# A change to a kernel

A Trainium2 kernel in raw Bass. Each change is traced through the code before it is run; then its result is given, and at the end why.

## The inputs

From the reference program:

~~~python
kernel_name = 'mk_gnn_preln_d1_gnn_r8_a41c92'
~~~

The reference program's inputs, by name, type and shape:

~~~text
x: float32 [12500, 64]
src: int32 [200000]
dst: int32 [200000]
edge_type_64: int32 [200000]
edge_weight1: float32 [200000, 1]
L0_gnn_basis: float32 [64, 64, 64]
L0_gnn_comp: float32 [64, 64]
L0_gnn_bias: float32 [64]
L0_gnn_res_w: float32 [64, 64]
L0_gnn_res_b: float32 [64]
L0_gnn_gamma: float32 [64]
L0_gnn_beta: float32 [64]
~~~

## The kernel

This version passes the check below. Parts that the changes do not touch are left out, as marked.

~~~python
import math
from contextlib import ExitStack
import concourse.bass as bass
from concourse import mybir
F32 = mybir.dt.float32
I32 = mybir.dt.int32
BF16 = mybir.dt.bfloat16
ALU = mybir.AluOpType
ACT = mybir.ActivationFunctionType
AX = mybir.AxisListType.X
P = 128
BANK = 512
LN_EPS = 1e-5
BN_EPS = 1e-5
GT = 8
GE = GT * P
CLS = 8
NZB = 4
ZT = 4
NZS = 4
NY = 26
NOH = 15
LNT = 14
HEAD = 512
HC = 4
HB = 8
NRING = 8
HEAD_ENDS = (209, 296, 362, 418, 467, HEAD)
HEAD_NODES = (5, 6, 7, 8, 9, 9)
SUM_NODES = 256
HALF = 32
NABS = 8
NHOH = 4
REL_STEP = 1
WIN_BLOCK = 12
WINS = (64, 72, 80, 88, 96, 108, 116, 124, 134, 142, 152)
WIN = max(WINS)
DONE_GROUP, DONE_NODES, DONE_STEP = 176, 9216, 5
def rgcn_kernel(nc, x, src, dst, etype, weight, basis, comp, bias, res_w, res_b, gamma, beta, out):
    N, F = x.shape
    E = src.shape[0]
    R = comp.shape[0]
    NT = math.ceil(N / P)
    LAST = N - (NT - 1) * P
    NQ = NT // 2
    NCH = math.ceil(NT * P / BANK)
    NCLS = R // CLS
    NG = math.ceil(E / GE)
    LE = E - (NG - 1) * GE
    NTILES = math.ceil(E / P)
    HG = HEAD // GT
    NGZ = NG - HG
    GA, GB = math.ceil(NGZ / 2), NGZ // 2
    EH = HEAD * P
    HR = HEAD // HC
    NHB = HEAD // HB
    NHK = len(HEAD_ENDS)
    NZT = NTILES - HEAD
    NLN = NT // LNT
    assert NLN + 2 == F // CLS + 1 and NT % 2 == 0 and NT % LNT == 0 and CLS * F == BANK and F == 64 and R == 2 * HALF
    assert 64 < GB <= GA <= P and HEAD % GT == 0 and HEAD % HB == 0 and HR <= P and len(WINS) * WIN_BLOCK == NGZ
    units = [(g, range(GT)) for g in range(NGZ - 1)] + [(NGZ - 1, range(NZT - (NGZ - 1) * GT))]
    seq = [(HEAD + g * GT + i, u, k, len(tiles)) for u, (g, tiles) in enumerate(units) for k, i in enumerate(tiles)]
    assert len(seq) == NZT
    unit_end = [n for n, (_, _, k, size) in enumerate(seq) if k == size - 1]
    def window(u):
        return WINS[u // WIN_BLOCK]
    chunk_of = [sum(t >= end for end in HEAD_ENDS) for t in range(HEAD)]
    chunk_from = (0,) + HEAD_ENDS[:-1]
    METAS = ["key", "lo", "hi", ("idx", 0), ("rel", 0), ("wgt", 0), ("idx", 1), ("rel", 1), ("wgt", 1), "hstats", "zstats"]
    METAS_AT = 4
    HKEYS_AT, ZROWS_AT = 2, 3
    EPI = 2 * BANK
    NEPI = math.ceil(NT * P / EPI)
    EPI_EARLY = DONE_NODES // EPI
    epi_width = [min(BANK, NT * P // 2 - n * BANK) for n in range(NEPI)]
# ... lines 77 to 79 left out
    DUMP = NT * P
    ROWS = DUMP + P
# ... lines 82 to 90 left out
    HEAD_FROM, HEAD_UNTIL = 4, unit_end[done_unit] - 2 * NOH
# ... lines 92 to 99 left out
    table = nc.dram_tensor("z_table", [NCLS * N * CLS, F], F32)
    accd = nc.dram_tensor("acc_rows", [ROWS, F], F32)
    hd = nc.dram_tensor("head_rows", [NHB, P, HB * F], F32)
    wd = nc.dram_tensor("w_full", [P, HALF * F], F32)
    with ExitStack() as ctx:
        def sb(name, shape, dt=F32):
            return ctx.enter_context(nc.sbuf_tensor(name, shape, dt))
        def sem(name):
            return ctx.enter_context(nc.semaphore(name))
        ARENA = NT * P + SUM_NODES + 16
        NCLEAR, NSC = math.ceil(ARENA / 2048), SUM_NODES * HALF // 2048
        acc = sb("acc", [P, ARENA])
# ... lines 112 to 114 left out
        dst_i, src_i, ety_i = (zr_i[:, k] for k in range(3))
# ... lines 116 to 123 left out
        def rest(size):
            free[0] += size
            assert free[0] <= NCH * BANK
            return rflat[:, free[0] - size:free[0]]
        hs = rest(2 * HB * F).rearrange("p (b i f) -> p b i f", b=2, f=F)
        hsq = rest(HB * F).rearrange("p (i f) -> p i f", f=F)
        wf = rest(HALF * F).rearrange("p (r f) -> p r f", f=F)
        ab = rest(NABS * 2 * F).rearrange("p (s a f) -> p s a f", s=NABS, f=F)
        hoh = rest(NHOH * max(HEAD_NODES) * HALF).rearrange("p (s n) -> p s n", s=NHOH)
        wp = sb("wp", [P, 3, R + 1, F], BF16)
        shared = sb("shared", [P, max(NY * F + NOH * WIN, 4 * BANK + 2 * LNT * F)])
        rem = shared[:, 0:2 * BANK].rearrange("p (s n) -> p s n", s=2)
        sq = shared[:, 2 * BANK:2 * BANK + 2 * LNT * F].rearrange("p (s t f) -> p s t f", s=2, f=F)
        xdup = shared[:, 2 * BANK + 2 * LNT * F:4 * BANK + 2 * LNT * F].rearrange("p (s t a f) -> p s t a f", s=2, a=2, f=F)
        base_h, span_h = (acc[0:1, k * HEAD:(k + 1) * HEAD] for k in range(2))
        ys = shared[:, 0:NY * F].rearrange("p (s f) -> p s f", f=F)
        oh = shared[:, NY * F:NY * F + NOH * WIN].rearrange("p (s n) -> p s n", n=WIN)
        gdstb, geq, gjunk = (shared[:, k * P:(k + 1) * P] for k in range(3))
        x2l = sb("x2l", [F, BANK], BF16)
        zst = sb("zst", [P, NZS, ZT, BANK])
        zflat = zst[:, :, :, :].rearrange("p s t n -> p (s t n)")
        wcopy = zst[:, NZS - 1, :, :].rearrange("p t n -> p (t n)").rearrange("p (r f) -> p r f", f=F)
        xo = zflat[:, 0:NT * F].rearrange("p (t f) -> p t f", f=F)
        sacc = zflat[:, 0:SUM_NODES * HALF]
        mom = sb("mom", [P, 4, NT])
        idx_all = sb("idx_all", [P, NG * GT], I32)
        rel_all = sb("rel_all", [P, NG * GT])
        wgt_all = sb("wgt_all", [P, NG * GT])
        hi_all = sb("hi_all", [P, HEAD])
        hsrc_i, hsrc_f = idx_all[:, HEAD:HEAD + HC * P], idx_all[:, HEAD:HEAD + HC * P].bitcast(F32)
        hmod_i = idx_all[:, HEAD + HC * P:HEAD + 2 * HC * P]
        hmask_f = hmod_i.bitcast(F32)
        hkey_f, hdst_i = rel_all[:, HEAD:HEAD + HC * P], rel_all[:, HEAD:HEAD + HC * P].bitcast(I32)
        hety_i = rel_all[:, HEAD + HC * P:HEAD + 2 * HC * P].bitcast(I32)
        hlo_f, hhi_f = (wgt_all[:, HEAD + k * HC * P:HEAD + (k + 1) * HC * P] for k in range(2))
        hspan = sb("hspan", [P, 2, HC])
        off_i = sb("off_i", [1, HEAD], I32)
        chunk_i = sb("chunk_i", [1, NHK], I32)
        chunk_f = sb("chunk_f", [1, NHK])
# ... lines 163 to 174 left out
        cols = sb("cols", [P, 4])
# ... lines 176 to 191 left out
        zps = ctx.enter_context(nc.psum_tensor("zps", [P, NZB, BANK], F32))
        aps = ctx.enter_context(nc.psum_tensor("aps", [P, 2, BANK], F32))
        mps = ctx.enter_context(nc.psum_tensor("mps", [P, 2, BANK], F32))
# ... lines 195 to 205 left out
        s_xo, s_xre = sem("s_xo"), sem("s_xre")
        s_zst = [sem(f"s_zst{k}") for k in range(NZS)]
        s_wcopy, s_wd, s_wf = sem("s_wcopy"), sem("s_wd"), sem("s_wf")
        s_hcast, s_hrow, s_hidx = sem("s_hcast"), sem("s_hrow"), sem("s_hidx")
        s_hg = [sem(f"s_hg{k}") for k in range(NRING)]
        s_hst = [sem(f"s_hst{k}") for k in range(NRING)]
        s_met, s_mt, s_me = sem("s_met"), sem("s_mt"), sem("s_me")
        s_flag = sem("s_flag")
        s_y = [sem(f"s_y{k}") for k in range(NY)]
        s_oh, s_agg, s_acc = sem("s_oh"), sem("s_agg"), sem("s_acc")
        s_hld = [sem(f"s_hld{k}") for k in range(2)]
        s_hc, s_hsq, s_hvar, s_hdev, s_hw, s_hrelu, s_hab = (
            sem(n) for n in ("s_hc", "s_hsq", "s_hvar", "s_hdev", "s_hw", "s_hrelu", "s_hab"))
        s_hoh, s_hagg, s_hadd, s_rel, s_flush, s_hout = (
            sem(n) for n in ("s_hoh", "s_hagg", "s_hadd", "s_rel", "s_flush", "s_hout"))
        s_dv, s_tail = sem("s_dv"), sem("s_tail")
        s_sum = sem("s_sum")
        s_g = {k: sem(f"s_g_{k}") for k in
               ("ld", "fix", "me", "zero", "clr", "bcast", "row", "idx", "y", "mul", "mm", "sum", "add", "back", "tp", "tc", "go")}
        s_e1, s_eh, s_ey, s_bst, s_st, s_sc, s_o, s_oc, s_out = (
            sem(n) for n in ("s_e1", "s_eh", "s_ey", "s_bst", "s_st", "s_sc", "s_o", "s_oc", "s_out"))
        s_cols = sem("s_cols")
        AHEAD = 2
# ... lines 229 to 256 left out
        def bank_of(job):
            return zps[:, at[job] % NZB, :]
        NST = NCLS // ZT
        STORES = [(t, h) for t in range(NT) for h in range(NST)]
        zview = table[:, :].rearrange("(n r) f -> n (r f)", r=R)
        def head_due(n):
            return max(0, min(NHB, int((62 + 3.05 * n - 34) / (1.28 * HB))))
        def evac_done_of_store(n):
            return 1 + ZT * (n + 1)
        def table_landed(e):
            for k in range(NZS):
                e.wait_ge(s_zst[k], 16 * len(range(k, len(STORES), NZS)))
        def head_stored(e):
            for k in range(NRING):
                e.wait_ge(s_hst[k], 16 * len(range(k, NHB, NRING)))
        def fast_path_flag(e):
            e.wait_ge(s_flag, 1)
            return e.value_load(flag_i[0:1, 0:1], min_val=0, max_val=1)
        block = ctx.enter_context(nc.Block())
        @block.sync
        def _(e):
            xv = x[0:(NT - 1) * P, :].rearrange("(t p) f -> p t f", p=P)
            for c in range(NLN):
                t0, t1 = c * LNT, min((c + 1) * LNT, NT - 1)
                e.dma_start(xr[:, t0:t1, :], xv[:, t0:t1, :]).then_inc(s_x[c], 16)
            e.wait_ge(s_pad, 1)
            e.dma_start(xr[0:LAST, NT - 1, :], x[(NT - 1) * P:N, :]).then_inc(s_x[NLN - 1], 16)
            e.wait_ge(s_pad, 2)
            for arr, to in ((dst, dst_i), (src, src_i), (etype, ety_i), (weight, wgt_f)):
                g1 = EH + GA * GE
                e.dma_start(to[0:GA, 0, :], arr[EH:g1].rearrange("(g n) -> g n", n=GE)).then_inc(s_zin, 16)
                e.dma_start(to[0:64, 1, :], arr[g1:g1 + 64 * GE].rearrange("(g n) -> g n", n=GE)).then_inc(s_zin, 16)
                e.dma_start(to[64:GB - 1, 1, :], arr[g1 + 64 * GE:(NG - 1) * GE].rearrange("(g n) -> g n", n=GE)).then_inc(s_zin, 16)
                e.dma_start(to[GB - 1:GB, 1, 0:LE], arr[E - LE:E].rearrange("(g n) -> g n", n=LE)).then_inc(s_zin, 16)
                if arr is not weight:
                    e.dma_start(to[GB - 1:GB, 1, LE:GE], arr[E - (GE - LE):E].rearrange("(g n) -> g n", n=GE - LE)).then_inc(s_zin, 16)
            def store_head(b):
                e.wait_ge(s_hg[b % NRING], 16 * HB * (b // NRING + 1))
                e.dma_start(hd[b, :, :], ring[:, b % NRING, :, :].rearrange("p i f -> p (i f)")).then_inc(s_hst[b % NRING], 16)
            stored = 0
            for n, (t, h) in enumerate(STORES):
                if n == 0:
                    e.wait_ge(s_wcopy, 2 * F // CLS)
                    e.dma_start(wd[:, :], wcopy.rearrange("p r f -> p (r f)")).then_inc(s_wd, 16)
                while stored < head_due(n):
# ... lines 302 to 305 left out
                e.dma_start(zview[t * P:t * P + rows, h * ZT * BANK:(h + 1) * ZT * BANK],
                            zst[0:rows, n % NZS, :, :].rearrange("p k n -> p (k n)")).then_inc(s_zst[n % NZS], 16)
            for b in range(stored, NHB):
                store_head(b)
            flag = fast_path_flag(e)
            with e.If(flag < 1):
                e.wait_ge(s_me, len(METAS))
                head_stored(e)
                whole = E // P
                for arr, to in ((src, idx_all), (dst, rel_all[:, :].bitcast(I32)), (etype, acc_i), (weight, wgt_all)):
                    e.dma_start(to[:, 0:whole], arr[0:whole * P].rearrange("(t p) -> p t", p=P),
                                allow_slow_non_contiguous=True).then_inc(s_g["ld"], 16)
                    e.dma_start(to[0:E - whole * P, whole:whole + 1], arr[whole * P:E].rearrange("(p t) -> p t", t=1)).then_inc(s_g["ld"], 16)
                    if arr is not weight:
                        e.dma_start(to[E - whole * P:P, whole:whole + 1],
# ... lines 321 to 325 left out
                for a, b in zip(cuts, cuts[1:]):
                    e.dma_start(av[:, a:b], zflat[:, 0:b - a]).then_inc(s_g["clr"], 16)
                e.wait_ge(s_g["add"], 16 * NTILES)
                e.wait_ge(s_g["clr"], 16 * (len(cuts) - 1))
                e.dma_start(xo, accd[0:NT * P, :].rearrange("(t p) f -> p t f", p=P)).then_inc(s_g["back"], 16)
                e.wait_ge(s_sum, 1)
            with e.Else():
                e.wait_ge(s_ez, emptied[s_ez])
                e.wait_ge(s_wd, 16)
                e.dma_start(wf.rearrange("p r f -> p (r f)"), wd[:, :]).then_inc(s_wf, 16)
                head_stored(e)
                for b in range(NHB):
                    if b >= 2:
                        e.wait_ge(s_hab, HB * (b - 1))
                    e.dma_start(hs[:, b % 2, :, :].rearrange("p i f -> p (i f)"), hd[b, :, :]).then_inc(s_hld[b % 2], 16)
                e.wait_ge(s_rel, NHK)
            table_landed(e)
            e.dma_start(xo[:, 0:NT - 1, :], xv).then_inc(s_xre, 16)
            e.dma_start(xo[0:LAST, NT - 1, :], x[(NT - 1) * P:N, :]).then_inc(s_xre, 16)
            ov = out[0:(NT - 1) * P, :].rearrange("(t p) f -> p t f", p=P)
            for n, t0 in enumerate(range(0, NT, 8)):
                t1 = min(t0 + 8, NT - 1)
                e.wait_ge(s_oc, n + 1)
                e.dma_start(ov[:, t0:t1, :], xo[:, t0:t1, :]).then_inc(s_out, 16)
# ... lines 350 to 352 left out
        def _(e):
            e.memset(ident[:, :], 0.0).then_inc(s_pc, 1)
            e.memset(stack2[:, :], 0.0).then_inc(s_pc, 1)
            e.memset(lower[:, :], 0.0).then_inc(s_pc, 1)
            e.memset(ones[:, :], 1.0)
            e.wait_ge(s_pc, 3)
            e.affine_select(out=ident[:, :], in_=ident[:, :], compare_op=ALU.not_equal, fill=1.0,
                            base=0, pattern=[[-1, P]], channel_multiplier=1).then_inc(s_cst, 1)
            e.affine_select(out=lower[:, :], in_=lower[:, :], compare_op=ALU.is_ge, fill=1.0,
                            base=0, pattern=[[1, P]], channel_multiplier=-1).then_inc(s_cst, 1)
            e.affine_select(out=stack2[:, :], in_=stack2[:, :], compare_op=ALU.not_equal, fill=1.0,
                            base=0, pattern=[[-1, F]], channel_multiplier=1).then_inc(s_pc, 1)
            e.wait_ge(s_pc, 4)
            e.affine_select(out=stack2[:, :], in_=stack2[:, :], compare_op=ALU.not_equal, fill=1.0,
                            base=-F, pattern=[[-1, F]], channel_multiplier=1).then_inc(s_cst, 1)
            e.iota(iota[:, :], [[1, max(HEAD_NODES) * HALF]], base=0, channel_multiplier=0,
                   allow_small_or_imprecise_dtypes=True).then_inc(s_cst, 1)
            e.iota(dumprow[:, :], [[1, 1]], base=DUMP, channel_multiplier=1,
                   allow_small_or_imprecise_dtypes=True).then_inc(s_cst, 1)
            e.wait_ge(s_hidx, 1)
            for t in range(HEAD):
                b, i = divmod(t, HB)
                if i == 0 and b >= NRING:
                    e.wait_ge(s_hst[b % NRING], 16 * (b // NRING))
                e.indirect_dma_start(out=ring[:, b % NRING, i, :], out_offset=None, in_=x,
                                     in_offset=bass.IndirectOffsetOnAxis(ap=idx_all[:, t:t + 1], axis=0)
                                     ).then_inc(s_hg[b % NRING], 16)
            flag = fast_path_flag(e)
            table_landed(e)
            with e.If(flag < 1):
                e.wait_ge(s_g["me"], 1)
                e.wait_ge(s_g["clr"], 16 * math.ceil(ROWS // P * F / 2048))
                with e.Fori(0, NTILES) as t:
                    e.tensor_copy(gidx[:, :], idx_all[:, bass.ds(t, 1)]).then_inc(s_g["idx"], 1)
                    e.wait_ge(s_g["idx"], t + 1)
                    e.sem_inc(s_g["go"], 1)
                    e.indirect_dma_start(out=gy[:, :], out_offset=None, in_=table[:, :],
                                         in_offset=bass.IndirectOffsetOnAxis(ap=gidx[:, :], axis=0)).then_inc(s_g["y"], 16)
                    e.wait_ge(s_g["sum"], t + 1)
                    e.sem_inc(s_g["go"], 1)
                    e.indirect_dma_start(out=accd[:, :], out_offset=bass.IndirectOffsetOnAxis(ap=gsidx[:, :], axis=0),
                                         in_=gsum[:, :], in_offset=None, compute_op=ALU.add).then_inc(s_g["add"], 16)
                    e.wait_ge(s_g["add"], t * 16 + 16)
            with e.Else():
                e.wait_ge(s_me, len(METAS))
                for t, (col, _, _, _) in enumerate(seq):
                    if t >= NY:
                        e.wait_ge(s_agg, t - NY + 1)
                    e.indirect_dma_start(out=ys[:, t % NY, :], out_offset=None, in_=table[:, :],
                                         in_offset=bass.IndirectOffsetOnAxis(ap=idx_all[:, col:col + 1], axis=0)
                                         ).then_inc(s_y[t % NY], 16)
        @block.scalar
        def _(e):
            def head_rows(arr):
                return arr[0:EH].rearrange("(p n) -> p n", p=HR)
            e.dma_start(hsrc_i[0:HR, :], head_rows(src)).then_inc(s_hsrc, 16)
            e.dma_start(comp_sb[:, :], comp).then_inc(s_small, 16)
            e.dma_start(resw_sb[:, 0:F], res_w).then_inc(s_small, 16)
            e.dma_start(resw_sb[:, F:2 * F], res_w).then_inc(s_small, 16)
            e.dma_start(basis_sb, basis).then_inc(s_basis, 16)
# ... lines 413 to 415 left out
            for k, v in enumerate((bias, res_b, gamma, beta)):
                for h in range(2):
                    e.dma_start(cols[h * F:(h + 1) * F, k:k + 1], v.rearrange("(f a) -> f a", a=1)).then_inc(s_cols, 16)
            def take(job, to, frm):
                e.wait_ge(s_pz, at[job] + 1)
                e.activation(to, frm, ACT.Copy).then_inc(s_ez, 1)
            def square(c):
                e.wait_ge(s_xc, c + 1)
                if c >= 2:
                    e.wait_ge(s_var, c - 1)
                e.activation(sq[:, c % 2, :, :], xr[:, c * LNT:(c + 1) * LNT, :], ACT.Square).then_inc(s_sq, 1)
            def deviation(c):
                e.wait_ge(s_var, c + 1)
                e.activation(mom[:, 3, c * LNT:(c + 1) * LNT], mom[:, 2, c * LNT:(c + 1) * LNT], ACT.Sqrt).then_inc(s_dev, 1)
            def first_part(n):
# ... lines 431 to 440 left out
                if kind == "w":
# ... lines 442 to 444 left out
                    e.activation(wcopy[F:P, :, o], frm[F:P, HALF:R], ACT.Copy).then_inc(s_wcopy, 1)
                e.activation(to, frm, ACT.Relu if kind == "x" else ACT.Copy).then_inc(s_p1, 1)
            def second_part(c):
                n = X0 + c
                w = min(BANK, NT * P - c * BANK)
                e.wait_ge(s_rem, n + 1)
                e.activation(xp[F:P, c, 0, 0:w], rem[F:P, n % 2, 0:w], ACT.Copy).then_inc(s_p2, 1)
            def products(c):
                for n in range(c * BANK // P * NST, min((c + 1) * BANK // P, NT) * NST):
                    t, h = STORES[n]
                    rows = LAST if t == NT - 1 else P
                    if n == NZS - 1:
                        e.wait_ge(s_wd, 16)
                    if n >= NZS:
                        e.wait_ge(s_zst[n % NZS], 16 * (n // NZS))
                    for i in range(ZT):
                        job = ("z", h * ZT + i, t)
                        take(job, zst[0:rows, n % NZS, i, :], bank_of(job)[0:rows, :])
# ... lines 463 to 475 left out
                        products(c - 2)
            second_part(NCH - 1)
            products(NCH - 2)
            products(NCH - 1)
            e.wait_ge(s_cols, 16 * 8)
            for n in range(NEPI):
                w = epi_width[n]
                e.wait_ge(s_pz, at["r", n] + 1)
                e.activation(res[:, n, 0:w], bank_of(("r", n))[:, 0:w], ACT.Relu, bias=cols[:, 1:2]).then_inc(s_ez, 1)
            flag = fast_path_flag(e)
            with e.If(flag >= 1):
                def clear(to):
                    w = to.shape[1]
                    return e.activation(to, ones[:, 0:1].broadcast_to([P, w]), ACT.Copy, scale=0.0)
                head_stored(e)
                e.wait_ge(s_me, len(METAS))
                for a in range(0, ARENA, 2048):
                    clear(acc[:, a:min(a + 2048, ARENA)]).then_inc(s_acc, 1)
                table_landed(e)
                for a in range(0, SUM_NODES * HALF, 2048):
                    clear(sacc[:, a:a + 2048]).then_inc(s_flush, 1)
                for kind, n, *_ in sums:
                    if kind == "centre":
                        e.wait_ge(s_hc, n + 1)
                        if n >= 1:
                            e.wait_ge(s_hvar, n)
                        e.activation(hsq[:, :, :], hs[:, n % 2, :, :], ACT.Square).then_inc(s_hsq, 1)
                        e.wait_ge(s_hsq, n + 1)
                        e.activation(hs[:, n % 2, :, :], hs[:, n % 2, :, :], ACT.Relu).then_inc(s_hrelu, 1)
                    elif kind == "spread":
                        e.wait_ge(s_hvar, n + 1)
                        e.activation(hm[:, n % 2, 2, :], hm[:, n % 2, 1, :], ACT.Sqrt).then_inc(s_hdev, 1)
                    elif kind == "factor":
                        e.wait_ge(s_hrelu, n + 1)
                        e.wait_ge(s_hw, n + 1)
                        for i in range(HB):
                            t = n * HB + i
                            if t >= NABS:
                                e.wait_ge(s_hagg, t - NABS + 1)
                            e.activation(ab[:, t % NABS, 0, :], hs[:, n % 2, i, :], ACT.Identity, scale=hw[:, n % 2, i, 0:1])
                            e.activation(ab[:, t % NABS, 1, :], hs[:, n % 2, i, :], ACT.Identity,
                                         scale=hw[:, n % 2, i, 1:2]).then_inc(s_hab, 1)
                    elif kind == "flush" and n + 1 < NHK:
                        e.wait_ge(s_rel, n + 1)
                        for a in range(0, SUM_NODES * HALF, 2048):
                            clear(sacc[:, a:a + 2048]).then_inc(s_flush, 1)
            for n, w in enumerate(epi_width):
                e.wait_ge(s_e1, n + 1)
                e.activation(acc[:, n * EPI:n * EPI + w], zps[:, n % NZB, 0:w], ACT.Relu, bias=cols[:, 0:1]).then_inc(s_eh, 1)
            e.wait_ge(s_st, 4)
            e.activation(bmv[:, 4:5], bmv[:, 3:4], ACT.Sqrt).then_inc(s_st, 1)
            e.wait_ge(s_st, 9)
            for n, w in enumerate(epi_width):
                y = acc[:, n * EPI:n * EPI + w]
                e.activation(y, y, ACT.Identity, scale=bmv[:, 6:7], bias=bmv[:, 8:9]).then_inc(s_sc, 1)
        @block.vector
        def _(e):
            steps = {s_dv: 0, s_tail: 0, s_g["fix"]: 0}
            def link(ins, s=s_dv):
                steps[s] += 1
                ins.then_inc(s, 1)
                e.wait_ge(s, steps[s])
# ... lines 538 to 541 left out
            def take_head(to_all):
                return e.tensor_copy(to_all[:, 0:HEAD].rearrange("p (g i) -> p i g", i=HC),
                                     mflat[:, 0:HC * P].rearrange("p (i g) -> p i g", i=HC)[:, :, 0:HR])
            def centre(c):
                t0, t1 = c * LNT, (c + 1) * LNT
                e.wait_ge(s_x[c], 32 if c == NLN - 1 else 16)
                link(e.tensor_reduce(mom[:, 0, t0:t1], xr[:, t0:t1, :], AX, ALU.add))
                link(e.tensor_scalar(mom[:, 1, t0:t1], mom[:, 0, t0:t1], 1.0 / F, None, ALU.mult))
                e.tensor_tensor(xr[:, t0:t1, :], xr[:, t0:t1, :],
                                mom[:, 1, t0:t1].unsqueeze(2).broadcast_to([P, LNT, F]), ALU.subtract).then_inc(s_xc, 1)
            def variance(c):
                t0, t1 = c * LNT, (c + 1) * LNT
                e.wait_ge(s_sq, c + 1)
                link(e.tensor_reduce(mom[:, 2, t0:t1], sq[:, c % 2, :, :], AX, ALU.add))
                e.tensor_scalar(mom[:, 2, t0:t1], mom[:, 2, t0:t1], 1.0 / F, LN_EPS, ALU.mult, ALU.add).then_inc(s_var, 1)
            def scale(c):
                t0, t1 = c * LNT, (c + 1) * LNT
                e.wait_ge(s_dev, c + 1)
                e.reciprocal(mom[:, 3, t0:t1], mom[:, 3, t0:t1]).then_inc(s_ln, 1)
            def duplicate(c):
                t0, t1 = c * BANK // P, min((c + 1) * BANK // P, NT)
                e.wait_ge(s_ln, math.ceil(t1 / LNT))
                if c >= 2:
                    e.wait_ge(s_pz, at["x", c - 2] + 1)
                e.tensor_tensor(xdup[:, c % 2, 0:t1 - t0, :, :],
                                xr[:, t0:t1, :].unsqueeze(2).broadcast_to([P, t1 - t0, 2, F]),
                                mom[:, 3, t0:t1].unsqueeze(2).unsqueeze(3).broadcast_to([P, t1 - t0, 2, F]),
                                ALU.mult).then_inc(s_dup, 1)
            def split(n):
                kind, *c = splits[n]
# ... lines 572 to 575 left out
                if kind != "x":
# ... lines 577 to 579 left out
                    else:
                        k, o0, o1 = slice(0, R), c[0] * CLS, (c[0] + 1) * CLS
                        frm = b.rearrange("p (o r) -> p r o", r=R)
                        r_all = rem[:, n % 2, :].rearrange("p (o r) -> p r o", r=R)
                    e.tensor_tensor(r_all, frm, wp[:, 0, k, o0:o1], ALU.subtract).then_inc(s_rem, 1)
                    if kind == "resw":
                        e.tensor_copy(wp[0:F, 2, k, o0:o1], wp[0:F, 0, k, o0:o1])
                    e.wait_ge(s_rem, n + 1)
                    link(e.tensor_copy(wp[:, 1, k, o0:o1], r_all))
                    e.tensor_tensor(wp[F:P, 2, k, o0:o1], r_all[F:P], wp[F:P, 1, k, o0:o1], ALU.subtract).then_inc(s_p2, 1)
                    e.sem_inc(s_ed, 1)
                else:
# ... lines 592 to 615 left out
            def stats_of_groups():
# ... lines 617 to 621 left out
                last.then_inc(s_me, 1)
                e.wait_ge(s_me, len(METAS))
                for k, w in enumerate(WINS):
                    at_k = 2 * NHK + k
# ... lines 626 to 629 left out
                e.scalar_tensor_tensor(out=flag_i[:, :], in0=flag_f[:, 1:2], scalar=0.0, in1=flag_f[:, 0:1],
                                       op0=ALU.is_le, op1=ALU.mult).then_inc(s_flag, 1)
            def tiles_of(a):
                return a[0:HR, :].rearrange("p (c n) -> p c n", c=HC)
            def base_of_tiles():
                return hspan[0:HR, 0, :].unsqueeze(2).broadcast_to([HR, HC, P])
            def keys_of_head():
                e.wait_ge(s_hin, 16 * 3)
                e.tensor_reduce(hspan[0:HR, 0, :], tiles_of(hdst_i), AX, ALU.min)
                link(e.tensor_reduce(hspan[0:HR, 1, :], tiles_of(hdst_i), AX, ALU.max))
                link(e.tensor_tensor(hspan[0:HR, 1, :], hspan[0:HR, 1, :], hspan[0:HR, 0, :], ALU.subtract))
                e.tensor_scalar(hmod_i[0:HR, :], hety_i[0:HR, :], HALF - 1, None, ALU.bitwise_and)
                link(e.tensor_tensor(tiles_of(hkey_f), tiles_of(hdst_i), base_of_tiles(), ALU.subtract))
                link(e.scalar_tensor_tensor(out=hkey_f[0:HR, :], in0=hkey_f[0:HR, :], scalar=float(HALF), in1=hmod_i[0:HR, :],
                                            op0=ALU.mult, op1=ALU.add))
                link(e.tensor_scalar(hmask_f[0:HR, :], hety_i[0:HR, :], float(HALF), None, ALU.is_ge))
                link(e.tensor_tensor(hhi_f[0:HR, :], hlo_f[0:HR, :], hmask_f[0:HR, :], ALU.mult))
                e.tensor_tensor(hlo_f[0:HR, :], hlo_f[0:HR, :], hhi_f[0:HR, :], ALU.subtract).then_inc(s_met, 1)
            def rows_of_table(ch, g):
                e.wait_ge(s_zin, 16 * 19)
                e.tensor_reduce(gstat[0:g, ch, 0:1], dst_i[0:g, ch, :], AX, ALU.min)
                link(e.tensor_reduce(gstat[0:g, ch, 1:2], dst_i[0:g, ch, :], AX, ALU.max))
                e.tensor_scalar(rel_f[0:g, ch, :], dst_i[0:g, ch, :], gstat[0:g, ch, 0:1], None, ALU.subtract)
                e.tensor_tensor(gstat[0:g, ch, 2:3], gstat[0:g, ch, 1:2], gstat[0:g, ch, 0:1], ALU.subtract)
                e.scalar_tensor_tensor(out=idx_f[0:g, ch, :], in0=src_i[0:g, ch, :], scalar=float(R),
                                       in1=ety_i[0:g, ch, :], op0=ALU.mult, op1=ALU.add).then_inc(s_met, 1)
            def take_meta(n):
                what = METAS[n]
                e.wait_ge(s_mt, n + 1)
                if what == "hstats":
                    stats_of_head()
                elif what == "zstats":
# ... lines 662 to 693 left out
            def moments(n):
                w = epi_width[n]
                y = acc[:, n * EPI:n * EPI + w]
                e.wait_ge(s_eh, n + 1)
                e.tensor_tensor(y, y, res[:, n, 0:w], ALU.add).then_inc(s_ey, 1)
                e.wait_ge(s_ey, n + 1)
                if n < NEPI - 1:
                    e.bn_stats(bst[:, n, :], y).then_inc(s_bst, 1)
                else:
                    e.bn_stats(bst[0:F, n, :], y[0:F, :])
                    e.bn_stats(bst[F:P, n, :], y[F:P, 0:w - (P - LAST)]).then_inc(s_bst, 1)
            flag = fast_path_flag(e)
            with e.If(flag < 1):
# ... lines 707 to 709 left out
                link(e.scalar_tensor_tensor(out=idx_all[:, 0:NTILES], in0=idx_all[:, 0:NTILES], scalar=float(R),
                                            in1=acc_i[:, 0:NTILES], op0=ALU.mult, op1=ALU.add), s_g["fix"])
                e.memset(acc[:, :], 0.0).then_inc(s_g["me"], 1)
                table_landed(e)
                e.memset(zflat[:, 0:2048], 0.0).then_inc(s_g["zero"], 1)
                e.wait_ge(s_g["me"], 1)
                with e.Fori(0, NTILES) as t:
                    e.tensor_copy(gdst[:, 0:1], rel_all[:, bass.ds(t, 1)])
                    e.tensor_copy(gdst[:, 1:2], wgt_all[:, bass.ds(t, 1)]).then_inc(s_g["mul"], 1)
                    e.wait_ge(s_g["mul"], t * 4 + 1)
                    e.tensor_scalar(gdstb[:, :], ones[:, :], gdst[:, 0:1], None, ALU.mult).then_inc(s_g["bcast"], 1)
                    e.wait_ge(s_g["row"], t + 1)
                    e.tensor_scalar(geq[:, :], mps[:, 0, 0:P], gdst[:, 0:1], None, ALU.is_equal).then_inc(s_g["mul"], 1)
                    e.tensor_tensor(gnum[:, 1:2], dumprow[:, :], gdst[:, 0:1], ALU.subtract)
                    e.wait_ge(s_g["mul"], t * 4 + 2)
                    e.scalar_tensor_tensor(out=gjunk[:, :], in0=geq[:, :], scalar=1.0, in1=lower[:, :],
                                           op0=ALU.mult, op1=ALU.mult, accum_out=gnum[:, 0:1]).then_inc(s_g["mul"], 1)
                    e.wait_ge(s_g["mul"], t * 4 + 3)
                    e.tensor_scalar(gnum[:, 2:3], gnum[:, 0:1], 0.0, None, ALU.is_gt).then_inc(s_g["mul"], 1)
                    e.wait_ge(s_g["mul"], t * 4 + 4)
                    e.wait_ge(s_g["idx"], t + 1)
                    e.scalar_tensor_tensor(out=gsidx[:, :], in0=gnum[:, 1:2], scalar=gnum[:, 2:3], in1=gdst[:, 0:1],
                                           op0=ALU.mult, op1=ALU.add)
                    e.wait_ge(s_g["y"], t * 16 + 16)
                    e.tensor_scalar(gyn[:, :], gy[:, :], gdst[:, 1:2], None, ALU.mult).then_inc(s_g["tc"], 1)
                    e.wait_ge(s_g["mm"], t + 1)
                    e.tensor_copy(gsum[:, :], mps[:, 1, 0:F]).then_inc(s_g["sum"], 1)
                for q in range(NQ):
                    e.wait_ge(s_g["tp"], q + 1)
                    e.tensor_copy(acc[0:F, 2 * q * P:(2 * q + 1) * P], aps[0:F, q % 2, 0:P])
                    e.tensor_copy(acc[F:P, (2 * q + 1) * P:(2 * q + 2) * P], aps[F:P, q % 2, 0:P]).then_inc(s_g["back"], 1)
                e.engine_nop().then_inc(s_sum, 1)
                for n in range(EPI_EARLY):
                    moments(n)
            with e.Else():
                regs = [[e.alloc_register(f"off{k}_{i}") for i in range(HB)] for k in range(2)]
                added = [0]
                def add_up(u):
                    added[0] += 1
                    base = e.value_load(base_i[0:1, u:u + 1], min_val=0, max_val=N - 1)
                    e.wait_ge(s_agg, unit_end[u] + 1)
                    e.wait_ge(s_acc, u + NCLEAR)
                    win = acc[:, bass.ds(base, window(u))]
                    e.tensor_tensor(win, win, aps[:, u % 2, 0:window(u)], ALU.add).then_inc(s_acc, 1)
                def add_head(t):
                    b, i = divmod(t, HB)
                    w = HEAD_NODES[chunk_of[t]] * HALF
                    off = e.snap(regs[b % 2][i], min_val=0, max_val=SUM_NODES * HALF - w)
                    e.wait_ge(s_hagg, t + 1)
                    e.wait_ge(s_hadd, t)
                    e.wait_ge(s_flush, NSC * (chunk_of[t] + 1))
                    win = sacc[:, bass.ds(off, w)]
                    e.tensor_tensor(win, win, mps[:, t % 2, 0:w], ALU.add).then_inc(s_hadd, 1)
                for kind, t, *_ in sums:
                    if kind == "tile":
                        col, u, k, size = seq[t]
                        w = window(u)
                        if t >= NOH:
                            e.wait_ge(s_agg, t - NOH + 1)
                        e.tensor_scalar(oh[:, t % NOH, 0:w], iota[:, 0:w], rel_all[:, col:col + 1], wgt_all[:, col:col + 1],
                                        ALU.is_equal, ALU.mult).then_inc(s_oh, 1)
                        if k == size - 1 and u >= 1:
                            add_up(u - 1)
# ... lines 773 to 847 left out
        def _(e):
            def transpose(to, frm, k):
                return e.matmul(to, lhsT=frm, rhs=ident[0:k, 0:k], is_transpose=True, start=True, stop=True)
            def bank(job):
                if at[job] >= NZB:
                    e.wait_ge(*nth[jobs[at[job] - NZB]])
                return bank_of(job)
            def head_tiles(frm):
                for i in range(HC):
                    last = transpose(mflat[:, i * P:i * P + HR], frm[0:HR, i * P:(i + 1) * P], HR)
                return last
# ... lines 859 to 874 left out
            def transposed_x(c):
                b = bank(("x", c))
                t0, t1 = c * BANK // P, min((c + 1) * BANK // P, NT)
                e.wait_ge(s_dup, c + 1)
                for t in range(t0, t1):
                    last = transpose(b[:, (t - t0) * P:(t - t0 + 1) * P],
                                     xdup[:, c % 2, t - t0, :, :].rearrange("p a f -> p (a f)"), P)
                last.then_inc(s_pz, 1)
            def three_parts(to, stationary, moving):
                for a, (px, pw) in enumerate(((0, 0), (0, 1), (1, 2))):
                    last = e.matmul(to, lhsT=stationary(px, pw), rhs=moving(px, pw), start=(a == 0), stop=(a == 2))
                return last
            def product(c, t):
                b = bank(("z", c, t))
                ch, n0 = divmod(t * P, BANK)
                if c == 0 and n0 == 0:
                    e.wait_ge(s_xo, ch + 1)
                    e.wait_ge(s_p2, X0 + ch + 1)
                three_parts(b, lambda px, pw: xp[:, ch, px, n0:n0 + P],
                            lambda px, pw: wp[:, pw, c * CLS:(c + 1) * CLS, :].rearrange("p r f -> p (r f)")).then_inc(s_pz, 1)
            def residual(c):
                b = bank(("r", c))
                for ch in range(2 * c, min(2 * c + 2, NCH)):
                    tiles = min(BANK, NT * P - ch * BANK) // P
                    for h in range(2):
                        last = three_parts(
                            b[h * F:(h + 1) * F, (ch - 2 * c) * 2 * P:(ch - 2 * c) * 2 * P + tiles // 2 * P],
                            lambda px, pw: wp[:, pw, R, :],
                            lambda px, pw: xp[:, ch, px, 0:tiles * P].rearrange("p (t a n) -> p t a n", a=2, n=P)[:, :, h, :])
                last.then_inc(s_pz, 1)
            def meta(n):
# ... lines 906 to 918 left out
                elif n < 3:
                    e.wait_ge(s_met, 1)
                    head_tiles({"key": hkey_f, "lo": hlo_f, "hi": hhi_f}[what]).then_inc(s_mt, 1)
                else:
                    frm, ch = {"idx": idx_f, "rel": rel_f, "wgt": wgt_f}[what[0]], what[1]
                    g = (GA, GB)[ch]
                    e.wait_ge(s_met, ch + 2)
                    for i in range(GT):
                        last = transpose(mflat[:, i * P:i * P + g], frm[0:g, ch, i * P:(i + 1) * P], g)
# ... lines 928 to 939 left out
            def sum_halves(n):
                if n == 0:
                    e.wait_ge(s_ez, emptied[s_ez])
                if n >= NZB:
                    e.wait_ge(s_eh, n - NZB + 1)
                w = epi_width[n]
                both = acc[:, n * EPI:n * EPI + 2 * w].rearrange("p (t a n) -> p t a n", a=2, n=P)
                for h in range(2):
                    last = e.matmul(zps[h * F:(h + 1) * F, n % NZB, 0:w], lhsT=stack2[:, :], rhs=both[:, :, h, :],
                                    start=True, stop=True)
                last.then_inc(s_e1, 1)
            flag = fast_path_flag(e)
            with e.If(flag < 1):
# ... lines 953 to 959 left out
                for q in range(NQ):
                    if q >= 2:
                        e.wait_ge(s_g["back"], 16 + q - 1)
                    transpose(aps[:, q % 2, 0:P], xo[:, 2 * q:2 * q + 2, :].rearrange("p t f -> p (t f)"), P).then_inc(s_g["tp"], 1)
                e.wait_ge(s_sum, 1)
                for n in range(EPI_EARLY):
                    sum_halves(n)
            with e.Else():
                by_relation = sacc.rearrange("p (n r) -> p r n", r=HALF)
                for kind, t, *r in sums:
                    if kind == "tile":
                        _, u, k, size = seq[t]
                        if k == 0 and u >= 2:
                            e.wait_ge(s_acc, u - 1 + NCLEAR)
                        e.wait_ge(s_y[t % NY], 16 * (t // NY + 1))
                        e.wait_ge(s_oh, t + 1)
                        h, w = (k % 2) * F, window(u)
                        e.matmul(aps[h:h + F, u % 2, 0:w], lhsT=ys[:, t % NY, :], rhs=oh[:, t % NOH, 0:w],
                                 start=(k < 2), stop=(k >= size - 2)).then_inc(s_agg, 1)
                        if t in epi_after:
                            if t == epi_after[0]:
                                e.wait_ge(s_acc, done_unit + 1 + NCLEAR)
                                e.wait_ge(s_hout, NHK)
                            sum_halves(epi_after.index(t))
                    elif kind == "head":
                        w = HEAD_NODES[chunk_of[t]] * HALF
                        e.wait_ge(s_hab, t + 1)
                        e.wait_ge(s_hoh, t + 1)
                        if t >= 2:
# ... lines 989 to 1008 left out
            for n, w in enumerate(epi_width):
                e.wait_ge(s_sc, n + 1)
                if n >= NZB:
                    e.wait_ge(s_oc, n - NZB + 1)
                for q in range(w // P):
                    last = transpose(zps[:, n % NZB, q * P:(q + 1) * P], acc[:, n * EPI + q * P:n * EPI + (q + 1) * P], P)
                last.then_inc(s_o, 1)
_INS = ["x", "src", "dst", "edge_type_64", "edge_weight1", "L0_gnn_basis", "L0_gnn_comp", "L0_gnn_bias",
        "L0_gnn_res_w", "L0_gnn_res_b", "L0_gnn_gamma", "L0_gnn_beta"]
def kernel(**inputs):
# ... lines 1019 to 1023 left out
    for name in _INS:
# ... lines 1025 to 1028 left out
        args.append(nc.dram_tensor(f"in_{name}", a.shape, mybir.dt.from_np(a.dtype), kind="ExternalInput").ap())
    shape = inputs["x"].shape
    args.append(nc.dram_tensor("out_x", shape, F32, kind="ExternalOutput").ap())
# ... lines 1032 to 1035 left out
~~~

## The check

Each version is built for the chip and then run in the instruction-level simulator with its race detector on. The run must end, and the outputs must be finite and agree with the reference within bounds. A version can fail by a data race, a semaphore race, a deadlock, NaN or inf, wrong values, a read of memory that it has not written, or a refusal by the build. The simulator fills memory that was never written with NaN and refuses most reads of bytes that still belong to an earlier tile.

## Change 1, to the kernel above

~~~diff
--- before.py
+++ after.py
@@ -36,6 +36,9 @@
 WINS = (64, 72, 80, 88, 96, 108, 116, 124, 134, 142, 152)
 WIN = max(WINS)
 DONE_GROUP, DONE_NODES, DONE_STEP = 176, 9216, 5
+REGS = 32
+SP_EVERY, SP_FIRST, NSP = 50, 58, 3
+ACT_BATCH, ACT_REST, ACT_EPI, ACT_TILES, NACT = 13, 64, 10, 9, 2
 def rgcn_kernel(nc, x, src, dst, etype, weight, basis, comp, bias, res_w, res_b, gamma, beta, out):
     N, F = x.shape
     E = src.shape[0]
@@ -63,6 +66,28 @@
     seq = [(HEAD + g * GT + i, u, k, len(tiles)) for u, (g, tiles) in enumerate(units) for k, i in enumerate(tiles)]
     assert len(seq) == NZT
     unit_end = [n for n, (_, _, k, size) in enumerate(seq) if k == size - 1]
+    act_tile_at = []
+    for a in range(ACT_TILES):
+        rows = (a + 1) * P
+        if rows <= ACT_BATCH * NHB:
+            act_tile_at.append(rows * (NZT * 0.82) / (ACT_BATCH * NHB) + 40)
+        else:
+            act_tile_at.append(NZT * 0.82 + (rows - ACT_BATCH * NHB) * 0.36 + 40)
+    owner, queue_at, nsp, nact = {}, 0, 0, 0
+    for u, (_, tiles) in enumerate(units):
+        queue_at += len(tiles)
+        if u >= len(units) - 2:
+            continue
+        if nact < ACT_TILES and queue_at >= act_tile_at[nact]:
+            owner[unit_end[u]] = ("act", nact)
+            nact += 1
+        elif queue_at >= SP_FIRST + SP_EVERY * nsp + nsp + nact:
+            owner[unit_end[u]] = ("sp", nsp)
+            nsp += 1
+    assert nact == ACT_TILES
+    tiles_of_queue = {q: [t for t in sorted(owner) if owner[t][0] == q] for q in ("sp", "act")}
+    pool_tiles = [t for t in range(NZT) if t not in owner]
+    pool_nth = {t: q for q, t in enumerate(pool_tiles)}
     def window(u):
         return WINS[u // WIN_BLOCK]
     chunk_of = [sum(t >= end for end in HEAD_ENDS) for t in range(HEAD)]
@@ -131,6 +156,9 @@
         ab = rest(NABS * 2 * F).rearrange("p (s a f) -> p s a f", s=NABS, f=F)
         hoh = rest(NHOH * max(HEAD_NODES) * HALF).rearrange("p (s n) -> p s n", s=NHOH)
         wp = sb("wp", [P, 3, R + 1, F], BF16)
+        fetched = wp[:, :, :, :].rearrange("p a r f -> p (a r f)").bitcast(F32)
+        sp_rows = fetched[:, 0:NSP * F].rearrange("p (s f) -> p s f", f=F)
+        act_rows = fetched[:, NSP * F:(NSP + NACT) * F].rearrange("p (s f) -> p s f", f=F)
         shared = sb("shared", [P, max(NY * F + NOH * WIN, 4 * BANK + 2 * LNT * F)])
         rem = shared[:, 0:2 * BANK].rearrange("p (s n) -> p s n", s=2)
         sq = shared[:, 2 * BANK:2 * BANK + 2 * LNT * F].rearrange("p (s t f) -> p s t f", s=2, f=F)
@@ -150,6 +178,7 @@
         rel_all = sb("rel_all", [P, NG * GT])
         wgt_all = sb("wgt_all", [P, NG * GT])
         hi_all = sb("hi_all", [P, HEAD])
+        last_rows = sb("last_rows", [P, 2, P], I32)
         hsrc_i, hsrc_f = idx_all[:, HEAD:HEAD + HC * P], idx_all[:, HEAD:HEAD + HC * P].bitcast(F32)
         hmod_i = idx_all[:, HEAD + HC * P:HEAD + 2 * HC * P]
         hmask_f = hmod_i.bitcast(F32)
@@ -212,6 +241,8 @@
         s_met, s_mt, s_me = sem("s_met"), sem("s_mt"), sem("s_me")
         s_flag = sem("s_flag")
         s_y = [sem(f"s_y{k}") for k in range(NY)]
+        s_sp = [sem(f"s_sp{k}") for k in range(NSP)]
+        s_act = [sem(f"s_act{k}") for k in range(NACT)]
         s_oh, s_agg, s_acc = sem("s_oh"), sem("s_agg"), sem("s_acc")
         s_hld = [sem(f"s_hld{k}") for k in range(2)]
         s_hc, s_hsq, s_hvar, s_hdev, s_hw, s_hrelu, s_hab = (
@@ -272,6 +303,13 @@
         def fast_path_flag(e):
             e.wait_ge(s_flag, 1)
             return e.value_load(flag_i[0:1, 0:1], min_val=0, max_val=1)
+        def fetch(e, regs, t, r, to, landed):
+            u = seq[t][1]
+            ch, g = divmod(u, GA)
+            if r % REGS == 0:
+                e.load(regs, last_rows[g:g + 1, ch, r:r + REGS])
+            at_row = e.snap(regs[r % REGS], min_val=0, max_val=NCLS * N * CLS - 1)
+            e.dma_start(to[r:r + 1, :], table[bass.ds(at_row, 1), :]).then_inc(landed, 16)
         block = ctx.enter_context(nc.Block())
         @block.sync
         def _(e):
@@ -334,10 +372,16 @@
                 e.wait_ge(s_wd, 16)
                 e.dma_start(wf.rearrange("p r f -> p (r f)"), wd[:, :]).then_inc(s_wf, 16)
                 head_stored(e)
-                for b in range(NHB):
-                    if b >= 2:
-                        e.wait_ge(s_hab, HB * (b - 1))
-                    e.dma_start(hs[:, b % 2, :, :].rearrange("p i f -> p (i f)"), hd[b, :, :]).then_inc(s_hld[b % 2], 16)
+                for b in range(2):
+                    e.dma_start(hs[:, b, :, :].rearrange("p i f -> p (i f)"), hd[b, :, :]).then_inc(s_hld[b], 16)
+                table_landed(e)
+                e.wait_ge(s_met, 3)
+                regs = [e.alloc_register(f"sp_row{k}") for k in range(REGS)]
+                for j, t in enumerate(tiles_of_queue["sp"]):
+                    if j >= NSP:
+                        e.wait_ge(s_agg, tiles_of_queue["sp"][j - NSP] + 1)
+                    for r in range(P):
+                        fetch(e, regs, t, r, sp_rows[:, j % NSP, :], s_sp[j % NSP])
                 e.wait_ge(s_rel, NHK)
             table_landed(e)
             e.dma_start(xo[:, 0:NT - 1, :], xv).then_inc(s_xre, 16)
@@ -395,12 +439,13 @@
                     e.wait_ge(s_g["add"], t * 16 + 16)
             with e.Else():
                 e.wait_ge(s_me, len(METAS))
-                for t, (col, _, _, _) in enumerate(seq):
-                    if t >= NY:
-                        e.wait_ge(s_agg, t - NY + 1)
-                    e.indirect_dma_start(out=ys[:, t % NY, :], out_offset=None, in_=table[:, :],
+                for q, t in enumerate(pool_tiles):
+                    col = seq[t][0]
+                    if q >= NY:
+                        e.wait_ge(s_agg, pool_tiles[q - NY] + 1)
+                    e.indirect_dma_start(out=ys[:, q % NY, :], out_offset=None, in_=table[:, :],
                                          in_offset=bass.IndirectOffsetOnAxis(ap=idx_all[:, col:col + 1], axis=0)
-                                         ).then_inc(s_y[t % NY], 16)
+                                         ).then_inc(s_y[q % NY], 16)
         @block.scalar
         def _(e):
             def head_rows(arr):
@@ -482,6 +527,10 @@
                 w = epi_width[n]
                 e.wait_ge(s_pz, at["r", n] + 1)
                 e.activation(res[:, n, 0:w], bank_of(("r", n))[:, 0:w], ACT.Relu, bias=cols[:, 1:2]).then_inc(s_ez, 1)
+            def shifted(n):
+                w = epi_width[n]
+                e.wait_ge(s_e1, n + 1)
+                e.activation(acc[:, n * EPI:n * EPI + w], zps[:, n % NZB, 0:w], ACT.Relu, bias=cols[:, 0:1]).then_inc(s_eh, 1)
             flag = fast_path_flag(e)
             with e.If(flag >= 1):
                 def clear(to):
@@ -494,6 +543,16 @@
                 table_landed(e)
                 for a in range(0, SUM_NODES * HALF, 2048):
                     clear(sacc[:, a:a + 2048]).then_inc(s_flush, 1)
+                e.wait_ge(s_met, 3)
+                regs = [e.alloc_register(f"act_row{k}") for k in range(REGS)]
+                fetched_rows = [0]
+                def fetch_rows(count):
+                    for n in range(fetched_rows[0], min(fetched_rows[0] + count, ACT_TILES * P)):
+                        a, r = divmod(n, P)
+                        if r == 0 and a >= NACT:
+                            e.wait_ge(s_agg, tiles_of_queue["act"][a - NACT] + 1)
+                        fetch(e, regs, tiles_of_queue["act"][a], r, act_rows[:, a % NACT, :], s_act[a % NACT])
+                        fetched_rows[0] = n + 1
                 for kind, n, *_ in sums:
                     if kind == "centre":
                         e.wait_ge(s_hc, n + 1)
@@ -515,13 +574,24 @@
                             e.activation(ab[:, t % NABS, 0, :], hs[:, n % 2, i, :], ACT.Identity, scale=hw[:, n % 2, i, 0:1])
                             e.activation(ab[:, t % NABS, 1, :], hs[:, n % 2, i, :], ACT.Identity,
                                          scale=hw[:, n % 2, i, 1:2]).then_inc(s_hab, 1)
+                            fetch_rows(ACT_BATCH * (i + 1) // HB - ACT_BATCH * i // HB)
+                        if n + 2 < NHB:
+                            e.wait_ge(s_hab, HB * (n + 1))
+                            e.dma_start(hs[:, n % 2, :, :].rearrange("p i f -> p (i f)"), hd[n + 2, :, :]).then_inc(s_hld[n % 2], 16)
                     elif kind == "flush" and n + 1 < NHK:
                         e.wait_ge(s_rel, n + 1)
                         for a in range(0, SUM_NODES * HALF, 2048):
                             clear(sacc[:, a:a + 2048]).then_inc(s_flush, 1)
-            for n, w in enumerate(epi_width):
-                e.wait_ge(s_e1, n + 1)
-                e.activation(acc[:, n * EPI:n * EPI + w], zps[:, n % NZB, 0:w], ACT.Relu, bias=cols[:, 0:1]).then_inc(s_eh, 1)
+                fetch_rows(ACT_REST)
+                for n in range(EPI_EARLY):
+                    shifted(n)
+                    fetch_rows(ACT_EPI)
+                fetch_rows(ACT_TILES * P)
+            with e.Else():
+                for n in range(EPI_EARLY):
+                    shifted(n)
+            for n in range(EPI_EARLY, NEPI):
+                shifted(n)
             e.wait_ge(s_st, 4)
             e.activation(bmv[:, 4:5], bmv[:, 3:4], ACT.Sqrt).then_inc(s_st, 1)
             e.wait_ge(s_st, 9)
@@ -648,6 +718,8 @@
             def rows_of_table(ch, g):
                 e.wait_ge(s_zin, 16 * 19)
                 e.tensor_reduce(gstat[0:g, ch, 0:1], dst_i[0:g, ch, :], AX, ALU.min)
+                e.scalar_tensor_tensor(out=last_rows[0:g, ch, :], in0=src_i[0:g, ch, GE - P:GE], scalar=float(R),
+                                       in1=ety_i[0:g, ch, GE - P:GE], op0=ALU.mult, op1=ALU.add)
                 link(e.tensor_reduce(gstat[0:g, ch, 1:2], dst_i[0:g, ch, :], AX, ALU.max))
                 e.tensor_scalar(rel_f[0:g, ch, :], dst_i[0:g, ch, :], gstat[0:g, ch, 0:1], None, ALU.subtract)
                 e.tensor_tensor(gstat[0:g, ch, 2:3], gstat[0:g, ch, 1:2], gstat[0:g, ch, 0:1], ALU.subtract)
@@ -971,10 +1043,21 @@
                         _, u, k, size = seq[t]
                         if k == 0 and u >= 2:
                             e.wait_ge(s_acc, u - 1 + NCLEAR)
-                        e.wait_ge(s_y[t % NY], 16 * (t // NY + 1))
+                        if t in pool_nth:
+                            q = pool_nth[t]
+                            e.wait_ge(s_y[q % NY], 16 * (q // NY + 1))
+                            rows = ys[:, q % NY, :]
+                        elif owner[t][0] == "sp":
+                            j = owner[t][1]
+                            e.wait_ge(s_sp[j % NSP], 16 * P * (j // NSP + 1))
+                            rows = sp_rows[:, j % NSP, :]
+                        else:
+                            j = owner[t][1]
+                            e.wait_ge(s_act[j % NACT], 16 * P * (j // NACT + 1))
+                            rows = act_rows[:, j % NACT, :]
                         e.wait_ge(s_oh, t + 1)
                         h, w = (k % 2) * F, window(u)
-                        e.matmul(aps[h:h + F, u % 2, 0:w], lhsT=ys[:, t % NY, :], rhs=oh[:, t % NOH, 0:w],
+                        e.matmul(aps[h:h + F, u % 2, 0:w], lhsT=rows, rhs=oh[:, t % NOH, 0:w],
                                  start=(k < 2), stop=(k >= size - 2)).then_inc(s_agg, 1)
                         if t in epi_after:
                             if t == epi_after[0]:
~~~

### Trace

1. Hunks in order.
 - New constants: REGS=32, NSP=3, NACT=2, ACT_TILES=9.
 - Host-side lists `owner`, `tiles_of_queue`, `pool_tiles`, `pool_nth`.
 - `sp_rows` and `act_rows` are laid over `wp`, bitcast to F32.
 - New SBUF `last_rows` [P,2,P] I32; new semaphores `s_sp[3]`, `s_act[2]`.
 - `fetch`: register load, then a one-row DMA from `table`.
 - Sync: only two `hs` loads remain, then the fetch loop.
 - GpSimd: gathers only `pool_tiles`, ring slot `q % NY`.
 - Scalar: `shifted`, `fetch_rows`, `hs` loads n+2, and an Else branch.
 - Vector: one write of `last_rows`.
 - Tensor: picks `rows` by owner.

2. Sizes. `len(WINS) * WIN_BLOCK == NGZ` gives NGZ = 132, so GA = GB = 66. `NLN + 2 == 9` gives NLN = 7, NT = 98. HG = 64 and NG = 196. NZT is at most 1056, and 1049 or more. `wp` holds 3·65·64 = 12480 bf16, or 6240 fp32; the rings need 5·64 = 320. The view fits. `last_rows` adds 1 KiB. The SBUF total depends on allocations in left-out lines, so it cannot be formed; growth is small.

3. Ownership by hand, NZT ≈ 1056. For a=0, rows=128: 128·866/832+40 ≈ 173, so the unit ending at 176 is chosen, t=175. For a=5, rows=768: about 839, t=839. For a=6, rows=896 > 832: 866+23+40 ≈ 929. a=7: about 975. a=8: about 1021, queue count 1024, u=127, below 130. `assert nact == ACT_TILES` holds. SP tiles start at queue count 64 (t=63) and recur about every 51. The last two units are excluded, so the partial group is never owned.

4. Are the row numbers right? An owned tile is k=7 of its unit. Its indices in `idx_f` are columns 896..1023, since the transpose takes `i * P:(i + 1) * P`. `last_rows` takes `GE - P:GE`, the same columns, with the same formula src·R+etype. `divmod(u, GA)` sends u=0..65 to chunk 0 and u=66.. to chunk 1, matching the loads `to[0:GA, 0, :]` and then chunk 1. N·64 is at most 98·128·64 ≈ 803k, under 2^24, so the fp32 ALU result is exact and converts to int32 cleanly. DMA row r lands on partition r, the same edge as one-hot column `col`. Correct.

5. Who writes `last_rows` before the register load? The Vector write is followed by the `link` and then by the instruction that increments `s_met`. `keys_of_head` gives 1, and the two `rows_of_table` calls give 2 and 3, as the Tensor waits `ch + 2` confirm. Both fetchers `wait_ge(s_met, 3)`. Vector is a strict FIFO by the Trainium skill's TensorE page, and the link's wait on a later instruction lies between them. The write waits for `s_zin` 16·19, so all source bytes are present. Ordered.

6. Can a fetch overwrite `wp` while it is still needed? The last readers are `product` and `residual` on Tensor. Sync waits `e.wait_ge(s_ez, emptied[s_ez])` and then `table_landed`; `s_ez` includes the `res` evacuations, each behind `s_pz`. Scalar itself waits for every `("r", n)` before the flag, then for `table_landed`, which covers all z products. The Vector writes of `wp` precede those products through `s_p2`. No reader of `wp` is printed later. Closed by the `s_pz` waits.

7. Ring reuse and semaphores. Sync, j=0..2: no wait. j=3: waits for `s_agg` of SP tile 0, then issues 128 DMAs onto `s_sp[0]`. Tensor wants 16·128·1 = 2048 for j=0 and 4096 for j=3. Many DMAs share the semaphore, and the Trainium skill's DMA page warns that intermediate values prove nothing. Here the wait is for the full total of all 128, and the next round is issued only after the matmul that consumed the former. Around 20 SP tiles give at most about 14336. Scalar a=8: slot 0, wait 2048·5 = 10240, after act tile 6. Sound.

8. Gather ring. q=26 waits `pool_tiles[0] + 1`; Tensor waits `s_y[q % NY]` for `16 * (q // NY + 1)`. Matmuls complete in program order, so an `s_agg` count of t+1 means tile t is done. Both sides use the same q.

9. Moved `hs` loads. Formerly b waited `HB * (b - 1)`; with b = n+2 that is `HB * (n + 1)`, the same count. Scalar passed `head_stored` before. `s_hld[0]` now receives from Sync (b=0) and Scalar (b=2), but b=2 is issued after factor 0, which consumed b=0, so the waits cannot be met by the wrong increment. Might the centre of n+2 precede factor n in `sums`? Then the old load would already have been stuck, since its `s_hab` came from the same Scalar order.

10. Deadlock during heads. Scalar has fetched 13·(n+1) rows after factor n. Act tile a completes at batch ≈ 9.85(a+1). Heads run from tile 4 (HEAD_FROM) to `unit_end[done_unit] - 30`. The line forming `done_unit` is left out; if it is group 176−64 = 112, the end is 873, about 13.6 tiles per batch. Act tile 0 is then complete near tile 134 and wanted at 175, a slack of three batches. Opposite direction: starting a=2 at row 256 (batch 19) waits for act tile 0 at t=175, about batch 12.6. Tensor and Vector need only a few batches ahead, all already issued by Scalar. Middle a=5: the start at batch 49 waits for act tile 3, near t≈575, batch 42. No cycle under that spacing; the body that builds `sums` is left out.

11. Epilogue. After heads 832 rows are done; `fetch_rows(64)` completes tile 6 (896), needed at about t=928, without waiting for `s_e1`. Then nine `shifted(n)` each with 10 rows reach 986, still inside tile 7, which finishes only after `shifted(8)`. Would Tensor block on tile 7 before `sum_halves(8)`? Tile 7 is at about t=975. The line of `epi_after` is left out; with DONE_STEP 5 from about 904, the ninth lies near 944 to 960, earlier than 975. Row 0 of tile 7 waits for tile 5 at 839, passed. Tile 8 starts after tile 6 at about 935, also reachable. `sum_halves(n)` waits on `s_eh` n−3, which Scalar supplies in order. The slow branch performs the same nine shifts in Else, so `s_eh` counts are unchanged.

12. Registers and operands. Each group loads 32 at r = 0, 32, 64, 96 and `snap`s one per row; the slice has 32 columns, so `r + REGS` ends at 128. `snap` handles the rewrite. 32 registers exceed the 16 that Vector allocates; the Trainium skill does not state the number available. A plain fp32 row copy from Sync or Scalar is legal HWDGE. Matmul `lhsT` is fp32 on 128 partitions, as `ys` was.

13. Weighing. No fault found. The riskiest access is the DMA into `wp`, closed by `s_ez`/`s_pz` and `table_landed`; next is the Scalar fetch coupling, closed by the 40-tile slack and the late position of tile 7. Remaining risks are register or SBUF space and the left-out schedule. The forecast is a pass.

Verdict before the run: it passes the check (chance of passing: 77 in 100).

### Result

The version passed the check. It also gave the right result on a Trainium2 chip.

## Why change 1 passed

A near version failed with a data race:

~~~text
RaceCondition: Single-core race (core 0)
WRITE(acc) without proper synchronization with prior op READ(acc) which is DVE instruction #106, but this WRITE is only synchronized with DVE instructions through #105.
Prior Instruction I-37110 : DVE TensorScalarPtr wait:S[s_dv]>=41 out=[dt.int32@last_rows_set:[[256, 66], [1, 128]]] in=[dt.int32@acc_set+2944:[[12816, 66], [1, 128]], 64, dt.int32@acc_set+4992:[[12816, 66], [1, 128]]] op0=AluOpType.mult reverse0=False op1=AluOpType.add reverse1=False apply_transpose=False is_tensor_scalar_addr=False is_scalar_tensor_tensor=True is_tensor_tensor_scan=False negate_second_output=False 
[cut]
~~~

From that version to this one:

~~~diff
--- before.py
+++ after.py
@@ -719,7 +719,7 @@
                 e.wait_ge(s_zin, 16 * 19)
                 e.tensor_reduce(gstat[0:g, ch, 0:1], dst_i[0:g, ch, :], AX, ALU.min)
-                link(e.tensor_reduce(gstat[0:g, ch, 1:2], dst_i[0:g, ch, :], AX, ALU.max))
                 e.scalar_tensor_tensor(out=last_rows[0:g, ch, :], in0=src_i[0:g, ch, GE - P:GE], scalar=float(R),
                                        in1=ety_i[0:g, ch, GE - P:GE], op0=ALU.mult, op1=ALU.add)
+                link(e.tensor_reduce(gstat[0:g, ch, 1:2], dst_i[0:g, ch, :], AX, ALU.max))
                 e.tensor_scalar(rel_f[0:g, ch, :], dst_i[0:g, ch, :], gstat[0:g, ch, 0:1], None, ALU.subtract)
                 e.tensor_tensor(gstat[0:g, ch, 2:3], gstat[0:g, ch, 1:2], gstat[0:g, ch, 0:1], ALU.subtract)
~~~

The easiest break was the new Vector read of `src_i` and `ety_i`. The message gives the operands: `acc_set+2944` and `+4992`, 66 partitions, 128 columns, output `last_rows`. They match 2048+896 and 4096+896, so the raw rows lie in `acc`.

In the near version that `scalar_tensor_tensor` came after `link(e.tensor_reduce(gstat[0:g, ch, 1:2], ...))`. It is the DVE instruction #106. The conflicting write is ordered only through #105, likely the linked reduce, on whose count (`s_dv` at least 41) #106 itself waited. The cut message does not name the writer. It is likely the `out=idx_f[0:g, ch, :]` write three Vector instructions later, in place over `src_i`, but the definition of `idx_f` is left out.

Here the read stands before the linked reduce. `link` increments on that reduce and waits, so the read, earlier on the same in-order engine, counts as finished before `rel_f` and `idx_f` are written. The rule comes from the message: between two Vector compute instructions, issue order does not order a read against a later overwrite. The Trainium skill likewise asks for a semaphore, in its case for a same-engine read after a write.

The other new accesses are closed too: `wp` by `s_ez`/`s_pz` and `table_landed`, and the fetch rings by `s_agg` and full totals of 2048 per round.

The trace in hindsight. The forecast was right. Step 5 came closest: it saw the link after the new write, but used it only to show that `last_rows` is complete before the fetchers read it. It did not ask whether the read of `src_i` and `ety_i` finishes before those bytes are overwritten, which is the hazard the near run shows. The recounts agree: 832+64+90 = 986 rows, and 2048·5 = 10240.

Step 10 rested on a guessed `done_unit` and the unseen body that builds `sums`; step 11 rested on an unseen `epi_after`. The pass settles their deadlock doubt and, from steps 2 and 12, whether the added SBUF and 32 registers fit.

To carry over. When an added Vector instruction reads a buffer whose bytes may be overwritten a few instructions later, check that a completion wait (here `link`) stands between that read and the overwrite, as well as between its output and its readers.
